# A change to a kernel

A Trainium2 kernel in Tile. Each change is traced through the code before it is run; then its result is given, and at the end why.

## The inputs

From the reference program:

~~~python
kernel_name = 'mk_gnn_resnorm_d1_gnn_r8_859a8e'
_drawn_inputs = setup_inputs
def setup_inputs(seed: int=0):
    np.random.seed(seed)
    _w = jnp.asarray
    def _rec_inputs():
        import jax
        import jax.numpy as jnp
        _gk = jax.random.key(seed)
        x = -0.0003713 + 1 * jax.random.normal(jax.random.fold_in(_gk, 1), (12500, 128), jnp.float32)
        src = jax.random.randint(jax.random.fold_in(_gk, 2), (200000,), 0, 12500, jnp.int32)
        dst = jax.random.randint(jax.random.fold_in(_gk, 3), (200000,), 0, 12500, jnp.int32)
        _o = jnp.argsort(dst, stable=True)
        src = src[_o]
        dst = dst[_o]
        edge_type_8 = jax.random.randint(jax.random.fold_in(_gk, 12), (200000,), 0, 8, jnp.int32)
        return (x, src, dst, edge_type_8)
    x, src, dst, edge_type_8 = _rec_inputs()
    def _L0_gnn_setup():
        import jax, jax.numpy as jnp
        import numpy as np
        N_NODES = 12500
        N_EDGES = 200000
        HIDDEN = 128
        N_REL = 8
        N_BASES = 8
        N_LAYERS = 2
        def _rgcn_conv(x, src, dst, et, basis, comp, root, bias):
            W = jnp.einsum('rb,bio->rio', comp, basis)
            xw = jnp.einsum('ni,rio->nro', x, W)
            msgs = xw[src, et]
            seg = dst * N_REL + et
            summed = jax.ops.segment_sum(msgs, seg, num_segments=N_NODES * N_REL)
            cnt = jax.ops.segment_sum(jnp.ones((msgs.shape[0],), x.dtype), seg, num_segments=N_NODES * N_REL)
            mean = summed / jnp.maximum(cnt, 1.0)[:, None]
            agg = mean.reshape(N_NODES, N_REL, HIDDEN).sum(axis=1)
            return agg + x @ root + bias
        key = jax.random.key(seed)
        ks = jax.random.split(key, 8)
        x = jax.random.normal(ks[0], (N_NODES, HIDDEN), dtype=jnp.float32)
        edge_index = jax.random.randint(ks[1], (2, N_EDGES), 0, N_NODES, dtype=jnp.int64)
        edge_type = jax.random.randint(ks[2], (N_EDGES,), 0, N_REL, dtype=jnp.int64)
        s = 1.0 / np.sqrt(HIDDEN)
        basis = jax.random.normal(ks[3], (N_LAYERS, N_BASES, HIDDEN, HIDDEN), dtype=jnp.float32) * s
        comp = jax.random.normal(ks[4], (N_LAYERS, N_REL, N_BASES), dtype=jnp.float32) * (1.0 / np.sqrt(N_BASES))
        root = jax.random.normal(ks[5], (N_LAYERS, HIDDEN, HIDDEN), dtype=jnp.float32) * s
        bias = jnp.zeros((N_LAYERS, HIDDEN), dtype=jnp.float32)
        return {'x': x, 'edge_index': edge_index, 'edge_type': edge_type, 'basis': basis, 'comp': comp, 'root': root, 'bias': bias}
    _L0_gnn_all = _L0_gnn_setup()
    _L0_gnn_in = {k: v for k, v in _L0_gnn_all.items() if k in ('basis', 'comp', 'root', 'bias')}
    del _L0_gnn_all
    return {'x': x, 'src': src, 'dst': dst, 'edge_type_8': edge_type_8, 'L0_gnn_basis': _L0_gnn_in['basis'], 'L0_gnn_comp': _L0_gnn_in['comp'], 'L0_gnn_root': _L0_gnn_in['root'], 'L0_gnn_bias': _L0_gnn_in['bias']}
def setup_inputs(seed=0):
    import zlib
    import numpy as np
    out = dict(_drawn_inputs(seed))
    spreads = {'L0_gnn_bias': (0.0, 0.1)}
    factors = {}
    for name, (base, spread) in spreads.items():
        noise = np.random.default_rng([zlib.crc32(name.encode()), seed]).standard_normal(out[name].shape)
        drawn = base * np.exp(spread * noise) if base else spread * noise
        out[name] = jnp.asarray(drawn.astype(out[name].dtype))
    for name, factor in factors.items():
        out[name] = (out[name] * factor).astype(out[name].dtype)
    return out
~~~

## The kernel

This version passes the check below. Parts that the changes do not touch are left out, as marked.

~~~python
from contextlib import ExitStack
import concourse.bass as bass
import concourse.tile as tile
from concourse import mybir
from concourse.masks import make_identity
from concourse._compat import with_exitstack
F32 = mybir.dt.float32
F16 = mybir.dt.float16
I32 = mybir.dt.int32
BF16 = mybir.dt.bfloat16
AF = mybir.ActivationFunctionType
ALU = mybir.AluOpType
# ... lines 13 to 29 left out
):
    nc = tc.nc
    P = 128
# ... lines 33 to 77 left out
    nc.gpsimd.iota(jmp, pattern=[[1, P]], base=0, channel_multiplier=-1)
# ... lines 79 to 81 left out
    nc.gpsimd.iota(lo_io, pattern=[[1, P]], base=0, channel_multiplier=0,
                   allow_small_or_imprecise_dtypes=True)
    hk_io = const.tile([P, NT * R], F16, name="hk_io")
    nc.gpsimd.iota(hk_io, pattern=[[1, NT * R]], base=0, channel_multiplier=0,
                   allow_small_or_imprecise_dtypes=True)
    spare = const.tile([P, 1], F32, name="spare")
    nc.gpsimd.iota(spare, pattern=[[0, 1]], base=SPARE, channel_multiplier=1,
# ... lines 89 to 266 left out
class Plan:
    def __init__(self, tc, lanes):
        nc = tc.nc
        self.engines = {"PE": nc.tensor, "ACT": nc.scalar, "DVE": nc.vector, "POOL": nc.gpsimd, "SP": nc.sync}
        self.sems = {e: tc.alloc_semaphore(f"s_{e}") for e in self.engines}
        self.lanes = {}
        for kind, n in lanes.items():
            for i in range(n):
                self.sems[kind, i] = tc.alloc_semaphore(f"s_{kind}{i}")
            self.lanes[kind] = [n, 0]
        self.ops = []
        self.count = {p: 0 for p in self.sems}
        self.writer, self.readers = {}, {}
        self.known = {e: {} for e in self.engines}
        self.signals = {e: set() for e in self.engines}
        self.lazy = False
    def mark(self, eng):
        self.signals[eng].add(self.count[eng])
    def add(self, eng, emit, reads=(), writes=(), lane=None, n=1, after=()):
        raw, war = {}, {}
        writes = list(writes) + [c for c in reads if c[0] in self.banks]
        def need(d, op):
            proc, at = self.ops[op][0:2]
            d[proc] = max(d.get(proc, 0), at)
        me = len(self.ops)
        for c in (*reads, *after):
            if c in self.writer:
                need(raw, self.writer[c])
        for c in writes:
            if c in self.writer:
                need(raw, self.writer[c])
            for op in self.readers.get(c, ()):
                need(war, op)
        for c in reads:
            self.readers.setdefault(c, []).append(me)
        for c in writes:
            self.writer[c] = me
            self.readers[c] = []
        if lane is not None:
            k, i = self.lanes[lane]
            proc = (lane, i)
            self.lanes[lane][1] = (i + 1) % k
            if self.count[proc]:
                need(war, self.last[proc])
            step = 16 * n
        else:
            proc, step = eng, 1
            if eng == "PE":
                raw.pop(eng, None)
                war.pop(eng, None)
        known = self.known[eng]
        waits = {}
        for d, exact in ((raw, True), (war, False)):
            for p, at in d.items():
                if known.get(p, 0) >= at or waits.get(p, 0) >= at:
                    continue
                if p in self.signals and (self.lazy or not exact):
                    later = [a for a in self.signals[p] if a >= at]
                    at = min(later) if later else at
                waits[p] = max(at, waits.get(p, 0))
        for p in list(waits):
            for o in waits:
                if o != p and self.seen[o, waits[o]].get(p, 0) >= waits[p]:
                    del waits[p]
                    break
        for p, at in waits.items():
            if p in self.signals:
                self.signals[p].add(at)
            for o, a in self.seen[p, at].items():
                known[o] = max(known.get(o, 0), a)
            known[p] = max(known.get(p, 0), at)
        self.count[proc] += step
        at = self.count[proc]
        self.seen[proc, at] = dict(known)
        if lane is not None:
            self.last[proc] = me
        self.ops.append((proc, at, eng, emit, waits))
    seen = None
    last = None
    banks = ("ps", "py", "po", "pt", "ct")
    def emit(self):
        value = {e: {a: i + 1 for i, a in enumerate(sorted(s))} for e, s in self.signals.items()}
        end = max(i for i, op in enumerate(self.ops) if op[2] == "SP")
        for i, (proc, at, eng, emit, waits) in enumerate(self.ops):
            if i == end:
# ... lines 352 to 357 stand in the diff
                    x.then_inc(self.sems[proc], 16)
            elif at in value[eng]:
                ins.then_inc(self.sems[eng], 1)
    def landed(self, stores):
        for p in self.last:
            if (p[0] in ("hw", "aq")) == stores:
                self.engines["SP"].wait_ge(self.sems[p], self.count[p])
class Ring:
    def __init__(self, pool, n, shape, dtype, name):
        self.name, self.at = name, 0
        self.tiles = n if pool is None else [pool.tile(shape, dtype, name=f"{name}{i}") for i in range(n)]
    def take(self):
        i = self.at
        self.at = (i + 1) % len(self.tiles)
        return self.tiles[i], (self.name, i)
@with_exitstack
def ordered_path(
    ctx: ExitStack,
    tc: tile.TileContext,
    bad: bass.AP,
    x: bass.AP,
    src: bass.AP,
    dst: bass.AP,
    et: bass.AP,
    basis: bass.AP,
    comp: bass.AP,
    root: bass.AP,
    bias: bass.AP,
    out: bass.AP,
):
    nc = tc.nc
    P = 128
    N, D = x.shape
    E = src.shape[0]
    L, NB = basis.shape[0], basis.shape[1]
    R = comp.shape[1]
    NT = (N + P - 1) // P
    K = P // R
    T = -(-E // P)
    LAST = E - (T - 1) * P
    B = -(-T // P)
    BF = T // P
    TL = T - BF * P
    Q = 8
    NQ = -(-T // Q)
    G = 8
    NG = -(-T // G)
    GB = P // G
    HALO = 48
    C = P + 2 * HALO
# ... lines 408 to 413 stand in the diff
    S = 8
    GN = P * S
    NX = -(-N // GN)
    HA = 24
    FIRST = 10
    TABLE = 50
    SOLO = 50
    FLAG = 100
    SOON = 16
    DONE = NT - 4
    FULL = NQ - 4
    BT = 4
    CAP = 32
    NW = 40
    BU = P // CAP
    NTL = -(-NT // BU)
    TU = 4
    NU = -(-NTL // TU)
    NGR = NTL * BU
    SEG = R * NW
    BR = 2
    EVERY = 5
    TURN = 4
    LATER = NT - 6
    FROM = 1
    ROUTED = list(range(FROM + 10 * EVERY // NU + 2, 192, EVERY))
    NR = len(ROUTED)
    SORT = 96
    assert D == P and R * K == P and B == BF + 1 and 1 < TL and LAST < P and BF % 4 == 0 and Q == G and N % 2 == 0
    assert ROUTED[-1] < NQ - 4 and LATER % TURN == 0 and SORT + 2 * NR + 2 < NG - 16
    main = slice(HALO, HALO + P)
    const = ctx.enter_context(tc.tile_pool(name="const", bufs=1))
    dram = ctx.enter_context(tc.tile_pool(name="dram", bufs=1, space=DRAM))
    psum = ctx.enter_context(tc.tile_pool(name="psum", bufs=1, space=PSUM))
    def keep(shape, dtype, name):
        return const.tile(shape, dtype, name=name)
    y_d = dram.tile([N * R, D], F32, name="y_d")
    w_d = dram.tile([L, R * D, D], F32, name="w_d")
    idx = keep([P, B * P], I32, "idx")
    idy = keep([P, B * P], I32, "idy")
    kr = keep([P, B * P], F32, "kr")
    w = keep([P, B * P], F32, "w")
    near = keep([P, B * P], F32, "near")
    pos = keep([P, B, 2 * R], F32, "pos")
    w_sb = keep([P, L, R + 1, D], F32, "w_sb")
    bias_t = keep([P, L], F32, "bias_t")
    eps = keep([P, 1], F32, "eps")
    ones = keep([P, 1], F32, "ones")
    ident = keep([P, P], F32, "ident")
    id_h = keep([P, P], F16, "id_h")
    jmp = keep([P, P], I32, "jmp")
    iota_f = keep([P, 2 * P], F32, "iota_f")
    part = keep([P, 1], I32, "part")
    over = {}
    at = HA * P
    def early(n, dtype, name, cells):
        nonlocal at
        over[name] = (at, at + n, cells)
        at += n
        return lambda arena: arena[:, over[name][0]:over[name][1]].bitcast(dtype)
    eq_f = [early(S4 * 4 * C // 2, F16, f"eq{i}", [("eq", i, s) for s in range(S4)]) for i in range(2)]
    low_f = early(4 * C, I32, "low", ["low"])
    key_f = early(4 * C // 2, F16, "key", ["key"])
    b_f = early(L * NB * D, F32, "b_sb", [("b_sb", l) for l in range(L)])
    src_f = early(B * P, I32, "src_i", [("src", b) for b in range(B)] + [("src", BF, 1), ("pad", "src")])
    tu_f = [early(4 * P, F32, f"tu{i}", [("tu", i)] + [("tu", i, b) for b in range(4)]) for i in range(3)]
    dx_f = early(B * C, I32, "dx", [("dx", b) for b in range(B)] + [("dx", 0, n) for n in (1, 2, 3)]
                 + [("dx", BF, 1), ("pad", "dx")])
    ex_f = early(B * C, I32, "ex", [("ex", b) for b in range(B)] + [("ex", 0, n) for n in (1, 2, 3)]
                 + [("ex", BF, 1), ("pad", "ex")])
    arena = keep([P, max(at, NT * P)], F32, "arena")
    hT = arena[:, :NT * P]
    dx, ex = (f(arena).rearrange("p (b c) -> p b c", b=B) for f in (dx_f, ex_f))
    src_i = src_f(arena).rearrange("p (b c) -> p b c", b=B)
    b_sb = b_f(arena).rearrange("p (l c) -> p l c", l=L)
    key = key_f(arena).rearrange("p (b c) -> p b c", b=4)
    low = low_f(arena).rearrange("p (b c) -> p b c", b=4)
    turns = Ring(None, [f(arena).rearrange("p (b c) -> p b c", b=4) for f in tu_f], None, None, "tu")
    eqs = Ring(None, [f(arena).rearrange("p (s b c) -> p s b c", s=S4, b=4) for f in eq_f], None, None, "eq")
    def h_cells(j):
        return [("h", j)] + [c for a, b, cells in over.values() if a < (j + 1) * P and b > j * P for c in cells]
    room = [NT * P]
    room_c = [c for a, b, cells in over.values() if b > NT * P for c in cells]
    def later_on(n):
        room[0] += n
        assert room[0] <= at
        return arena[:, room[0] - n:room[0]]
    free_at = max(b for n, (a, b, _) in over.items() if n.startswith("tu"))
    free_c = [c for a, b, cells in over.values() if b > free_at for c in cells]
    sort_from, sort_c = free_at, []
    def part_of(n, *cell):
        nonlocal free_at
        free_at += n
        assert free_at <= at
        sort_c.append(cell)
        return arena[:, free_at - n:free_at], cell
    NV = NR * Q
    grp_b = part_of(NV, "grp")
    val_b = part_of(NV * 3 // 2, "val")
    rank_b = part_of(NV, "rank")
    ta_b, tb_b = part_of(NV, "ta"), part_of(NV, "tb")
    oh_b = [part_of(BT * NGR // 2, "oh", i) for i in range(4)]
    v_b = [part_of(BT * 3 * CAP // 2, "v", i) for i in range(4)]
    j_b = part_of(BT * CAP // 2, "j")
    count_b = part_of(BT * NGR, "count")
    lo_b = [part_of(CAP // 2, "lo", i) for i in range(2)]
    sc_b = [part_of(2 * CAP, "sc", i) for i in range(2)]
    tri_b, one_b = part_of(P // 2, "tri"), part_of(P // 2, "one")
    zero_b = part_of(P, "zero")
    which_b = [part_of(2 * NW, "which", i) for i in range(2)]
    room_c += sort_c
    comp_sb = keep([P, L * R * NB], F32, "comp_sb")
    first = keep([P, B], F32, "first")
    mine = keep([P, GB], F32, "mine")
    base = keep([P, B, GB // 2, 2], F32, "base")
    small = {n: keep([P, 1], t, n) for n, t in (
        ("nb_i", I32), ("nb_n", F32), ("p_in", I32), ("p_inf", F32), ("p_g", I32), ("p_gf", F32),
        ("p_r", I32), ("p_rf", F32), ("p_b", I32), ("p_bf", F32))}
    pick = keep([P, NB + K], F32, "pick")
    mix = keep([P, L * R], F32, "mix")
    mixer = keep([P, L * R, K], F32, "mixer")
    sel = keep([P, G, K], F32, "sel")
    spread = keep([P, B, GB], F32, "spread")
    rows_r = Ring(const, AHEAD + 2, [P, Q, D], F32, "rows")
    dm_t = keep([P, 2, Q * 2 * P], F32, "dm")
    sT_r = Ring(const, 2, [P, R, G, K], F32, "sT")
    pl_r = Ring(const, 3, [P, 2 * P], F32, "pl")
    ys_r = Ring(const, 4, [P, D], F32, "ys")
    carry_r = Ring(const, 2, [P, P], F32, "carry")
    id_k = keep([P, P], F32, "id_k")
    id_r = keep([P, P], F32, "id_r")
    nfirst = keep([P, B], F32, "nfirst")
    yr_r = Ring(const, 2, [P, R, D], F32, "y_row")
    xg_r = Ring(const, 2, [P, S, D], F32, "x_g")
    wide_r = Ring(const, 2, [P, GN], F32, "wide")
    st_r = Ring(const, 2, [P, S, nc.vector.BN_STATS_DIM + nc.vector.BN_AGGR_DIM + 1], F32, "st")
    bank = psum.tile([P, 4 * P], I32, name="cols")
    cols = bank[:, :P].bitcast(F16)
    key_p = bank[:, P:P + 2 * W].bitcast(F16).rearrange("p (b c) -> p b c", b=4)
    s_b = [(psum.tile([P, 4, P], F32, name=f"s{i}"), ("ps", i)) for i in range(2)]
    y_full = (psum.tile([P, 4, P], F32, name="y"), ("py", 0))
    y_b = [(y_full[0][:, 0, :], y_full[1])]
    po_b = [(psum.tile([P, 4, P], F32, name=f"po{i}"), ("po", i)) for i in range(2)]
    pt_b = (psum.tile([P, 4, P], F32, name="pt"), ("pt", 0))
    ct_b = (psum.tile([P, 4, P], F32, name="ct"), ("ct", 0))
    y_b.append((ct_b[0][:, 0, :], ct_b[1]))
    fails = keep([P, B + 6], F32, "fails")
    fix = keep([P, 3], F32, "fix")
    fix_i = keep([P, 1], I32, "fix_i")
    real = keep([P, B], F32, "real")
    part_f = keep([P, 1], F32, "part_f")
    span = keep([P, B], F32, "span")
    lsp = keep([P, 2], F32, "lsp")
    off = keep([P, B], F32, "off")
    o2 = keep([P, B], F32, "o2")
    nb_f = keep([1, 1], F32, "nb_f")
    plan = Plan(tc, {"hw": 8, "aq": 4, "gq": 4})
    plan.seen, plan.last = {}, {}
    def vec(emit, reads=(), writes=()):
        plan.add("DVE", emit, reads, writes)
    def act(emit, reads=(), writes=()):
        plan.add("ACT", emit, reads, writes)
    def pe(emit, reads=(), writes=()):
        plan.add("PE", emit, reads, writes)
    def pool(emit, reads=(), writes=()):
        plan.add("POOL", emit, reads, writes)
    def load(out_t, in_t, reads=(), writes=(), q="SP"):
        e = nc.sync if q == "SP" else nc.scalar
        plan.add(q, lambda: e.dma_start(out_t, in_t), reads, writes, lane="hw" if q == "SP" else "aq")
    def copy(out_t, in_t, reads, writes):
        act(lambda: nc.scalar.activation(out_t, in_t, AF.Copy), reads, writes)
    def vcopy(out_t, in_t, reads, writes):
        vec(lambda: nc.vector.tensor_copy(out_t, in_t), reads, writes)
    def in_turn(emits):
        def emit():
            for e in emits:
                last = e()
            return last
        return emit
    rows_g = {}
    def floats(t, n):
        return t[:, n * P:(n + 1) * P]
    mixer_f = mixer.rearrange("p m k -> p (m k)")
    fix_rows, fix_dm = jmp.bitcast(F32), mixer_f
    fix_rows_c, fix_dm_c = ["jmp"], ["mixer"]
    y_done = [("y_d", j) for j in range(NT - 2)] + [("y_d", j, k) for j in (NT - 2, NT - 1) for k in (0, 1)]
    def gather(l, q):
        if q >= NQ or l == 1 and q in ROUTED:
            return
        t, cell = rows_r.take()
        rows_g[l, q] = (t, cell)
        ids = idx if l == 0 else idy
        b = q * Q // P
        reads = [("idy" if l else "idx", b)]
        if l == 0 and q == 0:
            reads = [("idx0", 0), ("idx0", Q // 2)]
        if l == 1 and q == 0:
            reads += y_done[:DONE]
        if l == 1 and q == SOON // Q:
            reads += y_done + ["fix_i"]
        table_t = x if l == 0 else y_d[:DONE * P * R, :] if q < SOON // Q else y_d
        fixes = l == 1 and q == SOON // Q
# ... lines 616 to 626 stand in the diff
                return ins
            return emit
        i0, n = q * Q, in_quad(q)
        after = [("done", l)] if q >= NQ - LATE else []
        if q == NQ - 2:
            for h in range(2):
                plan.add("POOL", some(i0 + h * 4, i0 + h * 4 + 4), reads, [cell + (h,)], lane="gq", n=4, after=after)
        elif l == 1 and q == NQ - 1:
            for i in range(n):
                plan.add("POOL", some(i0 + i, i0 + i + 1), reads, [cell + (i,)], lane="gq", n=1, after=after)
        else:
            plan.add("POOL", some(i0, i0 + n), reads,
                     [cell + (0,), cell + (1,)] + (fix_rows_c if fixes else []), lane="gq",
                     n=n + fixes, after=after)
    def gathers(l, o):
        if o + AHEAD < NQ - LATE:
            gather(l, o + AHEAD)
        elif NQ - LATE <= o + CLOSE < NQ:
            gather(l, o + CLOSE)
        return o + CLOSE == NQ - 1
    def mixers():
        for op, val, a, f in ((ALU.logical_shift_right, 4, "p_b", "p_bf"), (ALU.bitwise_and, K - 1, "p_r", "p_rf")):
            vec(lambda op=op, val=val, a=a: nc.vector.tensor_single_scalar(small[a], part, val, op=op), ["part"], [a])
            vec(lambda a=a, f=f: nc.vector.tensor_copy(small[f], small[a]), [a], [f])
        vec(lambda: nc.vector.tensor_scalar(pick[:, :NB], iota_f[:, :NB], small["p_bf"], None, op0=ALU.is_equal),
            ["iota", "p_bf"], ["pick0"])
        vec(lambda: nc.vector.tensor_scalar(pick[:, NB:NB + K], iota_f[:, :K], small["p_rf"], None, op0=ALU.is_equal),
            ["iota", "p_rf"], ["pick1"])
        c3 = comp_sb.rearrange("p (m b) -> p m b", b=NB)
        vec(lambda: nc.vector.tensor_tensor(c3, c3, pick[:, None, :NB].to_broadcast([P, L * R, NB]), op=ALU.mult),
            ["pick0"], ["comp"])
        vec(lambda: nc.vector.tensor_reduce(mix, c3, axis=AX.X, op=ALU.add), ["comp"], ["mix"])
        vec(lambda: nc.vector.tensor_tensor(mixer, mix.unsqueeze(2).to_broadcast([P, L * R, K]),
                                            pick[:, None, NB:NB + K].to_broadcast([P, L * R, K]), op=ALU.mult),
            ["mix", "pick1"], ["mixer"])
    def weights(l, banks):
        o, oc = yr_r.tiles[l], ("y_row", l)
        of = o.rearrange("p r d -> p (r d)")
        for h in range(2):
            b, bc = banks[h]
            pe(lambda b=b, h=h: nc.tensor.matmul(b.rearrange("p t d -> p (t d)"),
                                                 mixer[:, l * R:(l + 1) * R, :].rearrange("p r k -> p (r k)"),
                                                 b_sb[:, l, h * 4 * P:(h + 1) * 4 * P], start=True, stop=True),
               ["mixer", ("b_sb", l)], [bc])
            copy(of[:, h * 4 * P:(h + 1) * 4 * P], b.rearrange("p t d -> p (t d)"), [bc], [oc + (h,)])
        load(w_d[l].rearrange("(p i) o -> p (i o)", i=R), of, [oc + (0,), oc + (1,)], [("w_d", l)])
        load(w_sb[:, l, :R, :], w_d[l].rearrange("(r i) o -> i r o", r=R), [("w_d", l)], [("w", l, r) for r in range(R)])
    def rows(a, t0, n, c0, c1):
        return bass.AP(tensor=a.tensor, offset=a.offset + t0 * P + c0, ap=[[P, n], [1, c1 - c0]])
    def blocks(a, b0, b1, c0, c1):
        return bass.AP(tensor=a.tensor, offset=a.offset + b0 * P * P + c0,
                       ap=[[P, P], [P * P, b1 - b0], [1, c1 - c0]])
    groups = [(0, 1)] + [(b, min(b + 4, B)) for b in range(1, B, 4)]
    def load_ends(b0, b1):
        for q, a, t, nm in (("ACT", dst, dx, "dx"), ("SP", et, ex, "ex")):
            load(t[:, b0:min(b1, BF), :], blocks(a, b0, min(b1, BF), -HALO, P + HALO), [],
                 [(nm, b) for b in range(b0, min(b1, BF))], q)
            if b1 == B:
                load(t[:TL - 1, BF, :], rows(a, BF * P, TL - 1, -HALO, P + HALO), [("pad", nm)], [(nm, BF)], q)
                load(t[TL - 1:TL, BF, :HALO + LAST], rows(a, T - 1, 1, -HALO, LAST), [("pad", nm)],
                     [(nm, BF, 1)], q)
    def ends(nm, b0, b1):
        return [(nm, b) for b in range(b0, b1)] + ([(nm, BF, 1)] if b1 == B else [])
    def start():
        for q, t in (("SP", 0), ("ACT", Q // 2)):
            load(idx[:, t:t + Q // 2], bass.AP(tensor=src.tensor, offset=src.offset + t * P,
                                               ap=[[1, P], [P, Q // 2], [1, 1]]), [], [("idx0", t)], q)
        load(src_i[:, 0, :], rows(src, 0, P, 0, P), [], [("src", 0)], "ACT")
        pool(lambda: nc.gpsimd.iota(jmp, pattern=[[1, P]], base=0, channel_multiplier=-1), [], ["jmp"])
        pool(lambda: nc.gpsimd.iota(part, pattern=[[0, 1]], base=0, channel_multiplier=1), [], ["part"])
        pool(lambda: nc.gpsimd.iota(iota_f, pattern=[[1, 2 * P]], base=0, channel_multiplier=0,
                                    allow_small_or_imprecise_dtypes=True), [], ["iota"])
        pool(lambda: nc.gpsimd.iota(dx[:, BF, :], pattern=[[1, C]], base=N - (TL - 1) * P - HALO - LAST,
                                    channel_multiplier=P), [], [("pad", "dx")])
        vec(lambda: nc.vector.memset(dx[0:1, 0, :HALO], -1), [], [("dx", 0)])
        vec(lambda: nc.vector.memset(ex[0:1, 0, :HALO], R), [], [("ex", 0)])
        vec(lambda: nc.vector.memset(src_i[:, BF, :], 0), [], [("pad", "src")])
        vec(lambda: nc.vector.memset(ex[:, BF, :], R), [], [("pad", "ex")])
        vec(lambda: nc.vector.tensor_scalar(ident, jmp, 0.0, None, op0=ALU.is_equal), ["jmp"], ["ident"])
        for q, a, t, nm in (("ACT", dst, dx, "dx"), ("SP", et, ex, "ex")):
            load(t[0:1, 0, HALO:], rows(a, 0, 1, 0, P + HALO), [], [(nm, 0, 1)], q)
            load(t[1:113, 0, :], rows(a, 1, 112, -HALO, P + HALO), [], [(nm, 0, 2)], q)
            load(t[113:P, 0, :], rows(a, 113, P - 113, -HALO, P + HALO), [], [(nm, 0, 3)], q)
# ... lines 710 to 724 left out
    def turned(by, dst_t, name, src_t, src_c, b0, b1, skip=0):
# ... lines 726 to 833 left out
    def where():
# ... lines 835 to 850 left out
        for b in range(B):
            vec(lambda b=b: nc.vector.tensor_scalar(base[:, b], iota_f[:, :GB].rearrange("p (a c) -> p a c", c=2),
                                                    64.0, float(b * P * GB // 2 - P), op0=ALU.mult, op1=ALU.add),
                ["iota"], [("base", b)])
        bc = [("base", b) for b in range(B)]
        vec(lambda: nc.vector.tensor_scalar(base[:, :, :, 1], base[:, :, :, 1], 64.0, None, op0=ALU.add), bc, ["base"])
        vec(lambda: nc.vector.tensor_tensor(pos.rearrange("p b g -> p (b g)"), pf,
                                            base.rearrange("p b a c -> p (b a c)"), op=ALU.subtract),
            [pc, "base"] + bc, ["pos"])
# ... lines 860 to 899 left out
    def check_place():
        for emit, r, wr in (
            (lambda: nc.vector.tensor_scalar(real[:, BF:B], part_f, float(TL), None, op0=ALU.is_lt),
             ["part_f"], "real"),
            (lambda: nc.vector.tensor_tensor(spread, base.rearrange("p b a c -> p b (a c)"),
                                             mine[:, None, :].to_broadcast([P, B, GB]), op=ALU.mult),
             ["base", "mine"], "spread"),
# ... lines 907 to 982 left out
    def slot_hots(q):
        t, c = dms2[q] = dm2_r.take()
        o, oc = pl[q] = pl2_r.take()
        i0 = q * Q
        vec(in_turn([lambda i=i: nc.vector.tensor_scalar(
            t[:, i, :], cols[:, :2 * K], kr[:, i0 + i:i0 + i + 1], w[:, i0 + i:i0 + i + 1], op0=ALU.is_equal,
# ... lines 989 to 1090 left out
    def means(o, half=None):
# ... lines 1092 to 1094 left out
        def some(i0, i1):
            def emit():
                for i in range(i0, i1):
# ... lines 1098 to 1133 left out
    def place(g):
# ... lines 1135 to 1149 left out
        def emit():
            ins = nc.tensor.matmul(a, o[:m], t[:m], start=opens, stop=last and not root_in)
            if root_in:
                ins = nc.tensor.matmul(a[:, :rows_of(k)], w_sb[:, 0, R, :], xt, start=False, stop=last)
            return ins
# ... lines 1155 to 1240 left out
    def of_routed(t):
        q0 = ROUTED[0] * Q
        return t[:, q0:q0 + NR * EVERY * Q].rearrange("p (n k) -> p n k", k=EVERY * Q)[:, :, :Q]
    def values():
# ... lines 1245 to 1259 left out
        a, i1, i2 = of_routed(idy), ti, tb
        vec(lambda: nc.vector.tensor_single_scalar(i1, a, 10, op=ALU.logical_shift_right), ids, [ta_b[1]])
        yield vec(lambda: nc.vector.tensor_copy(grp, i1), [ta_b[1]], [grp_b[1]])
        vec(lambda: nc.vector.tensor_single_scalar(i1, a, 3, op=ALU.logical_shift_right), ids, [ta_b[1]])
        vec(lambda: nc.vector.tensor_single_scalar(i1, i1, P - 1, op=ALU.bitwise_and), [], [ta_b[1]])
        yield vec(lambda: nc.vector.tensor_scalar(val[:, :, :, 0], i1, 1.0, None, op0=ALU.add), [ta_b[1]], [val_b[1]])
        vec(lambda: nc.vector.tensor_single_scalar(i1, a, R - 1, op=ALU.bitwise_and), ids, [ta_b[1]])
        yield vec(lambda: nc.vector.tensor_scalar(i2, i1, float(NW), None, op0=ALU.mult), [ta_b[1]], [tb_b[1]])
# ... lines 1268 to 1567 left out
    for t in range(NR * NU + 5):
        steps_of.setdefault(FROM + t * EVERY // NU, []).append(t)
# ... lines 1570 to 1606 left out
    def place_sums(q, k, opens, last):
# ... lines 1608 to 1619 left out
        def emit():
            ins = nc.tensor.matmul(a, o[:m], t[:m], start=opens, stop=last and not root_in and not fixed)
            if fixed:
                ins = nc.tensor.matmul(a, fix_rows, fix_dm, start=False, stop=last and not root_in)
            if root_in:
                ins = nc.tensor.matmul(a[:, :rows_of(k)], w_sb[:, 1, R, :], ht[:, :rows_of(k)], start=False, stop=last)
            return ins
        pe(emit, reads, [ac])
        plan.mark("PE")
    def add_rows(q, k, opens, last, between_last=None):
# ... lines 1630 to 1638 left out
        def some(i0, i1):
            def emit():
                for i in range(i0, i1):
                    ins = nc.tensor.matmul(a, t[:, i, :], d[:, i, :],
# ... lines 1643 to 1645 left out
                return ins
# ... lines 1647 to 1818 left out
    def end():
# ... lines 1820 to 1831 left out
    plan.lazy = True
    for o in range(NG - 3):
# ... lines 1834 to 1851 left out
        if not opened:
            end()
# ... lines 1854 to 1894 left out
    plan.lazy = False
# ... lines 1896 to 1902 left out
    def placed(o):
# ... lines 1904 to 1907 left out
        end()
# ... lines 1909 to 1912 left out
    end()
# ... lines 1914 to 1961 left out
    plan.lazy = True
# ... lines 1963 to 1968 left out
        plan.lazy = not near_end
# ... lines 1970 to 2055 left out
    plan = ordered_path(tc, bad, x, src, dst, et, basis, comp, root, bias, out)
# ... lines 2057 to 2089 left out
~~~

## The check

Each version is built for the chip and then run in the instruction-level simulator with its race detector on. The run must end, and the outputs must be finite and agree with the reference within bounds. A version can fail by a data race, a semaphore race, a deadlock, NaN or inf, wrong values, a read of memory that it has not written, or a refusal by the build. The simulator fills memory that was never written with NaN and refuses most reads of bytes that still belong to an earlier tile. Tile gives a tile its slot at its first write; tiles of one tag take their slots in the order in which the code first writes them, while other ready work may be reordered; a deadlock over slots is found when the kernel is built.

## Change 1, to the kernel above

~~~diff
--- before.py
+++ after.py
@@ -352,6 +352,7 @@
                 self.landed(False)
             for p, a in sorted(waits.items(), key=str):
                 self.engines[eng].wait_ge(self.sems[p], value[p][a] if p in value else a)
+            self.now = self.sems[proc], at
             ins = emit()
             if proc != eng:
                 for x in ins if isinstance(ins, list) else [ins]:
@@ -408,6 +409,7 @@
     W = P + HALO
     S4 = 4
     AHEAD = 5
+    NEAR = 3
     CLOSE = 2
     LATE = 6
     H = R // 2
@@ -616,11 +618,15 @@
         def some(i0, i1):
             def emit():
                 ins = []
+                sem, end = plan.now
+                base = end - 16 * (i1 - i0 + (fixes and i0 == q * Q))
                 if fixes:
                     ins.append(nc.gpsimd.indirect_dma_start(
                         out=fix_rows, out_offset=None, in_=y_d,
                         in_offset=bass.IndirectOffsetOnAxis(ap=fix_i[:, 0:1], axis=0)))
                 for i in range(i0, i1):
+                    if len(ins) > NEAR:
+                        nc.gpsimd.wait_ge(sem, base + 16 * (len(ins) - NEAR))
                     ins.append(nc.gpsimd.indirect_dma_start(
                         out=t[:, i - q * Q, :], out_offset=None, in_=table_t,
                         in_offset=bass.IndirectOffsetOnAxis(ap=ids[:, i:i + 1], axis=0)))
~~~

### Trace

1. The hunks in order.
 - `Plan.emit` stores `self.now = self.sems[proc], at` before each `emit()`.
 - `NEAR = 3` is a new constant.
 - In `gather`, the inner `emit` derives `base` from the lane's end count and puts `nc.gpsimd.wait_ge(sem, base + 16 * (len(ins) - NEAR))` between the indirect DMAs of one batch. It touches the four `gq` lane semaphores and the Pool stream. No tile, bank, tag or shape changes.

2. Names. Does the inner `base` or `end` collide with the outer `base` tile or the `end()` function? Both are assigned inside the inner `emit`, so they are local there, and that closure uses neither outer object. `plan` is the object made by `plan = Plan(tc, ...)`. `self.now` is written immediately before `ins = emit()`, so the pair belongs to this operation.

3. Is `base` right? `add` does `self.count[proc] += step` with `step = 16 * n` and stores `at` after it.
 - Ordinary batch on a fresh lane: n = 8, `at` = 128, base = 128 - 16*8 = 0.
 - Layer 1, q = 2: `fixes` is true, n = 9, and `i0 == q * Q` holds. base = end - 144, matching nine increments.
 - q = NQ-2 = 194: two halves of n = 4, base = end - 64. q = 195 has 1563 - 1560 = 3 edge tiles. In layer 1 each is its own operation with n = 1.
 - ROUTED starts at 1 + 50//7 + 2 = 10, so q = 2 is really gathered.
 The arithmetic agrees everywhere.

4. Can the new waits hang? In the first batch, i = 0..3 issue without a wait. Before i = 4 `len(ins)` is 4, and the wait is base+16 = 16. Before i = 5, 6 and 7 it is 32, 48 and 64. By then 4, 5, 6 and 7 DMAs have been issued, worth 64, 80, 96 and 112 in full. In the q = 2 batch the last wait comes at `len(ins)` 8 and asks for base+80, with 128 already issued. Each wait can be reached without a later Pool instruction. The increments are attached after the list returns by `x.then_inc(self.sems[proc], 16)`, on the same instruction objects that were issued. No cycle appears.

5. Can a previous batch's increments on the same lane meet a new wait? `if self.count[proc]: need(war, self.last[proc])` makes the issuing engine know the lane's last operation complete to its full count before the next one. At the start of a batch the semaphore therefore stands exactly at `base`, and previous increments are excluded.

6. Which increments inside the batch can meet the wait for base+16? Four indirect DMAs are in flight then, each adding 16 to the same semaphore: i = 0, 1, 2 and 3. They write different slices `t[:, i - q * Q, :]`, and no wait orders their completion. The Trainium skill's DMA page says that DMAs through one engine start in order but are not ordered in completing their writes, that nothing orders them across the sixteen engines, and that two in flight sharing one semaphore can pass an intermediate threshold with the later one's engine increments. Sixteen can thus be reached from DMA 0, from DMA 2, or from a mixture.

7. Was that ambiguity present before? The only values waited on were the batch totals, through `waits` and `value[p][a] if p in value else a`. A total such as 128 needs all eight increments and has one meaning. The intermediate values 16, 32, 48 and 64 are new. At 64 seven DMAs are outstanding or finished and any 64 of 112 suffice. The same holds at q = 194 for halves of four? There `len(ins)` reaches only 3 before the last issue, so no wait is added. The singles and the three-tile batch add none either. Every eight-DMA batch does.

8. Does data depend on the new waits? The readers of `rows` cells still wait for the lane's full `at`, and the ring slot's previous readers are still waited for before the batch begins. The gathered values and the DRAM reads keep their ordering, so wrong values or a data race do not follow. The defect is confined to the meaning of the semaphore waits.

9. Pool neighbours: the added waits stall Pool during a batch, which only delays later work. Semaphore maxima are unchanged, since increments are unchanged.

10. Weighing. Bounds, names and progress close. What remains is step 6: in the very first gather, `wait_ge(sem, 16)` stands behind four unordered increments of 16 on one semaphore. This is structural on every schedule, and it is what a semaphore race means: different increments can meet the wait. The residual doubt is whether the detector treats increments from one Pool queue as ordered, in which case the version would pass. The forecast is a semaphore race at the first eight-DMA gather.

Verdict before the run: it fails with a semaphore race (chance of passing: 27 in 100).

### Result

The version failed with a semaphore race.

~~~text
SemaphoreRace: Pool (I-263) waits for semaphore $117 s_gq0 >= 16, which can be met by Pool (I-251) (incremented it to 16) and also by Pool (I-260) (incremented it to 64): on hardware the wait may pass after either.
~~~

## Trying a fix

Step 6 found this fault. The message's `s_gq0 >= 16` is `base + 16 * (4 - NEAR)` with `base` 0; I-251 and I-260 fit DMAs 0 and 3 of one batch. Each threshold must count every increment issued so far, so waits belong at whole groups of `NEAR + 1`.

~~~diff
--- before.py
+++ after.py
@@ -626,6 +626,6 @@
                         in_offset=bass.IndirectOffsetOnAxis(ap=fix_i[:, 0:1], axis=0)))
                 for i in range(i0, i1):
-                    if len(ins) > NEAR:
-                        nc.gpsimd.wait_ge(sem, base + 16 * (len(ins) - NEAR))
+                    if ins and len(ins) % (NEAR + 1) == 0:
+                        nc.gpsimd.wait_ge(sem, base + 16 * len(ins))
                     ins.append(nc.gpsimd.indirect_dma_start(
                         out=t[:, i - q * Q, :], out_offset=None, in_=table_t,
~~~

An eight-DMA batch now waits once, for `base + 64`, with exactly four increments issued; the other four follow that wait. The nine-DMA batch waits for `base + 64` and `base + 128`. At most `NEAR + 1` DMAs stay in flight, and batch totals are unchanged. No wait needs a DMA issued after it, so no deadlock arises. The remaining risk is a second fault between Pool and unprinted code, which looks small. Chance of passing: 90 in 100.

The patched version passed the check.

The run confirms that draining each group of `NEAR + 1` DMAs removes the ambiguous waits; it was not run on a chip. The patch cures the fault and gives up the sliding window: the fifth DMA waits for all four before it, not for one. The forecast's "At most `NEAR + 1` DMAs stay in flight" holds only inside one batch: the next batch may start on another of the four `gq` lanes, so more can be in flight.

## Why change 1 failed

The Trainium skill's DMA page gives the rule: two DMAs in flight on one semaphore make an intermediate value ambiguous. Among DMAs on one semaphore, an uncounted increment is safe only when it is ordered after the wait or after the counted increments. Before the change every wait on a `gq` lane took a batch total, and `need(war, self.last[proc])` closed one batch before the next used its lane.

On a chip the wait could pass early, but it guards only pacing: readers wait for the batch total. The printed lines show no corrupted data (not run).

The trace in hindsight. The forecast was right, and by the real cause. Step 6 decided it, and step 7 adds why batch totals are unambiguous; both hold. Recounted: the waits for 16, 32, 48 and 64 stand against 64, 80, 96 and 112 issued; the q = 2 batch has nine DMAs and a last wait at base+80; 1563 edge tiles leave three for q = 195; `ROUTED` starts at 10. The result settles the doubt in step 10: increments from one Pool queue's DMAs are not taken as ordered. Step 8 leans on left-out lines for the read lists of the `rows` cells, which the change does not touch. The patched version keeps steps 3 and 5 as they are and changes only which counts are waited for.

To carry over. When a change adds a wait for part of a batch of DMAs that share one semaphore, count the increments already issued at that wait: unless each one that the target does not count is ordered after those that it counts, several completions can meet it.
